# A change to a kernel

A Trainium2 kernel in Tile for eight cores. Each change is traced through the code before it is run; then its result is given, and at the end why.

## The inputs

From the reference program:

~~~python
kernel_name = 'mk_conv_preact_d2_conv_nchw384_ee4bc8'
~~~

The reference program's inputs, by name, type and shape, before any split over the cores:

~~~text
x: bfloat16 [16, 384, 32, 32]
L0_conv_qkv_w: bfloat16 [1152, 384]
L0_conv_proj_w: bfloat16 [384, 384]
L0_conv_proj_b: bfloat16 [384]
L1_conv_Wf: bfloat16 [384, 384]
L1_conv_bf: bfloat16 [384]
L1_conv_Wv: bfloat16 [384, 384]
L1_conv_bv: bfloat16 [384]
L1_conv_Wp: bfloat16 [384, 384]
L1_conv_bp: bfloat16 [384]
L1_conv_sim_alpha: bfloat16 [1]
L1_conv_sim_beta: bfloat16 [1]
~~~

## The kernel

This version passes the check below. Parts that the changes do not touch are left out, as marked.

~~~python
import concourse.bass as bass
import concourse.tile as tile
from concourse import mybir
from concourse.libnrt import (
    PhysicalAddress,
    get_dma_mask_from_physical,
    logical_to_physical_core_id,
)
BF = mybir.dt.bfloat16
F32 = mybir.dt.float32
AF = mybir.ActivationFunctionType
AL = mybir.AluOpType
AX = mybir.AxisListType
ET = mybir.EngineType
CORES = 8
P = 128
C = 384
KT = 3
N = 1024
HN = 512
HD0 = 32
SCALE = HD0 ** -0.5
EPS_GN = 1e-5
EPS2 = 1e-24
ALL = [list(range(CORES))]
def input_shard_spec():
    return {"x": (("core_a", "core_b"), None, None, None)}
def _phys(arm, rank):
    return logical_to_physical_core_id(
        arm.logical - arm.logical % CORES + rank, arm.node_id_4, trn_type="TRN2"
    )
def _bc(ap, axis, n):
    a = ap.unsqueeze(axis)
    shape = list(a.shape)
    shape[axis] = n
    return a.to_broadcast(shape)
class K:
    pass
def kernel(tc, ins, outs):
    nc = tc.nc
    out = outs[0]
    from contextlib import ExitStack
    with ExitStack() as keep, ExitStack() as es:
        _body(tc, nc, ins, out, keep, es)
class Step:
    def __init__(self, fn, pe=0, dve=0, need=0, gap=0, due=None, cols=None):
        self.cols = int(pe * 1.9) if cols is None else cols
        self.fn, self.pe, self.dve, self.need, self.gap, self.due = fn, pe, dve, need, gap, due
class Banks:
    def __init__(self, pool):
        self.pool, self.ids, self.pos = pool, [7], 0
    def use(self, ids):
        self.ids, self.pos = list(ids), 0
    def swap(self, old):
        b = self.ids[self.pos % len(self.ids)]
        rest = [self.ids[(self.pos + 1 + i) % len(self.ids)] for i in range(len(self.ids) - 1)]
        self.use(rest + ([] if old is None else [old]))
        return b
    def _next(self, dtype):
        b = self.ids[self.pos % len(self.ids)]
        self.pos += 1
        w = HN if dtype == F32 else 2 * HN
        return self.pool.tile([P, w], dtype, name=f"b{b}_{w}", offset=b * 2048)
    def full(self, dtype=F32):
        return self._next(dtype)
    def small(self, dtype=F32):
        return self._next(dtype)
class SafeBanks(Banks):
    def __init__(self, pool):
        self.pool = pool
    def _next(self, dtype):
        w = HN if dtype == F32 else 2 * HN
        return self.pool.tile([P, w], dtype, name=f"safe_{w}")
def _body(tc, nc, ins, out, keep, es):
    pool = lambda name, bufs: es.enter_context(tc.sbuf_pool(name=name, bufs=bufs))
    cp = keep.enter_context(tc.sbuf_pool(name="const", bufs=1))
    pp = pool("probs", 4)
    x3 = pool("x3", 3)
    d2 = pool("d2", 2)
    l1 = pool("l1s", 1)
    sp = pool("small", 3)
    psum = es.enter_context(tc.psum_pool(name="ps", bufs=1))
    bk = Banks(psum)
    x = ins["x"]
    hb = nc.sync.partition_id() % 2
    xf = x.rearrange("b (k p) h w -> b p k (h w)", p=P)
    V, A, G, T = nc.vector, nc.scalar, nc.gpsimd, nc.tensor
    g = G
    rounds = []
    for idx, kind in enumerate(("whole", "half", "half")):
        r = K()
        r.idx, r.half, r.safe = idx, kind == "half", False
        r.nch = 1 if r.half else 2
        rounds.append(r)
    last = rounds[-1]
    def load_x(r):
        r.x = x3.tile([P, KT, N], BF, name="x")
        for k in range(KT):
            if r.safe:
                nc.sync.dma_start(
                    r.x[:, k, :],
                    xf[bass.ds(hb * 2 + r.idx, 1), :, k, :].rearrange("b p n -> p (b n)"),
                )
            elif r.half:
                s = 1 + r.idx
                nc.sync.dma_start(r.x[:, k, 0:HN], xf[s, :, k, bass.ds(hb * HN, HN)])
                nc.sync.dma_start(
                    r.x[:, k, HN:N], xf[s, :, k, bass.ds(HN - hb * HN, HN)]
                )
            else:
                nc.sync.dma_start(
                    r.x[:, k, :], xf[bass.ds(hb, 1), :, k, :].rearrange("b p n -> p (b n)")
                )
    load_x(rounds[0])
    wq3 = [d2.tile([P, KT, HN], BF, name="xn1"), d2.tile([P, KT, HN], BF, name="xn1"),
           d2.tile([P, KT, HN], BF, name="f2")]
    wsrc = ins["L0_conv_qkv_w"].rearrange("(t p) c -> p t c", p=P)
    for t in (0, 3, 6, 7, 8, 1, 4, 2, 5):
        nc.sync.dma_start(wq3[t // 3][:, t % 3, 0:C], wsrc[:, t, :])
    names = ("L0_conv_proj_w", "L1_conv_Wf", "L1_conv_Wv", "L1_conv_Wp")
    wn = {}
    for nm, tag in zip(names, ("f", "f", "y", "y")):
        wn[nm] = d2.tile([P, KT, HN], BF, name=tag)
        nc.sync.dma_start(wn[nm][:, :, 0:C], ins[nm].rearrange("(t p) c -> p t c", p=P))
    def vec(nm, eng):
        b = cp.tile([P, KT], BF, name="b_" + nm)
        with nc.allow_non_contiguous_dma(reason="bias vectors"):
            nc.sync.dma_start(b[:], ins[nm].rearrange("(k p) -> p k", p=P))
        f = cp.tile([P, KT], F32, name="f_" + nm)
        eng.tensor_copy(f[:], b[:])
        return f
    ident = cp.tile([P, P], BF, name="ident")
    V.memset(ident[:], 1.0)
# ... lines 134 to 137 left out
    def band(t, pattern, base, mult, width, value):
        V.memset(t, value)
        g.affine_select(
            out=t, in_=t, compare_op=AL.is_ge, fill=0.0, base=base,
            pattern=pattern, channel_multiplier=mult,
        )
        g.affine_select(
            out=t, in_=t, compare_op=AL.is_ge, fill=0.0, base=width - 1 - base,
            pattern=[[-s, n] for s, n in pattern], channel_multiplier=-mult,
        )
    neghalf = cp.tile([P, 32], F32, name="neghalf")
    V.memset(neghalf[:], -0.5)
    ind = cp.tile([P, KT, 32], F32, name="ind")
    band(ind[:], [[P, KT], [-12, 32]], 0, 1, 12, 1.0 / 12.0)
    indT = cp.tile([32, C], F32, name="indT")
    band(indT[:], [[1, C]], 0, -12, 12, 1.0)
    wqkvT = cp.tile([P, KT, 9 * P], BF, name="wqkvT")
    wT = {nm: cp.tile([P, KT, C], BF, name="T_" + nm) for nm in wn}
    pjT, wfT, wvT, wpT = (wT[n] for n in names)
    def tr_w(jobs, act=False):
        ps = bk.full(BF)
        for b, (src, _) in enumerate(jobs):
            for k in range(KT):
                T.transpose(
                    ps[:, b * HN + k * P : b * HN + (k + 1) * P], src[:, k * P : (k + 1) * P], ident[:]
                )
        for b, (_, dst) in enumerate(jobs):
            (A.copy if act else V.tensor_copy)(
                dst, ps[:, b * HN : b * HN + C].rearrange("p (k c) -> p k c", k=KT)
            )
    def tr_qkv(ts, act):
        tr_w([(wq3[t // 3][:, t % 3, 0:C], wqkvT[:, :, t * P : (t + 1) * P]) for t in ts], act)
    def group_aggr(st, nchunk):
        mv = sp.tile([P, KT, 2], F32, name="mv")
        for k in range(KT):
            V.bn_aggr(mv[:, k, :], st[:, k, 0:nchunk, :].rearrange("p n s -> p (n s)"))
        sq = sp.tile([P, KT], F32, name="sq")
        V.tensor_tensor(sq[:], mv[:, :, 0], mv[:, :, 0], op=AL.mult)
        V.tensor_tensor(mv[:, :, 1], mv[:, :, 1], sq[:], op=AL.add)
        return mv
    def group_stats(mv):
        ps = bk.small()
        for k in range(KT):
            T.matmul(
                ps[0:32, 0:2], lhsT=ind[:, k, :], rhs=mv[:, k, :], start=k == 0, stop=k == KT - 1
            )
        gs = sp.tile([32, 2], F32, name="gs")
        V.tensor_copy(gs[:], ps[0:32, 0:2])
        return gs
    def group_rstd(gs, on_pool=True):
        sq = sp.tile([32, 1], F32, name="gsq")
        V.tensor_tensor(sq[:], gs[:, 0:1], gs[:, 0:1], op=AL.mult)
        gr = sp.tile([32, 2], F32, name="gr")
        V.tensor_copy(gr[:, 0:1], gs[:, 0:1])
        va = sp.tile([32, 1], F32, name="va")
        V.scalar_tensor_tensor(va[:], gs[:, 1:2], EPS_GN, sq[:], op0=AL.add, op1=AL.subtract)
        if on_pool:
            g.tensor_tensor(gr[:, 1:2], va[:], neghalf[0:32, 0:1], op=AL.pow)
            return gr
        I32 = mybir.dt.int32
        y = sp.tile([32, 1], F32, name="gy")
        a = sp.tile([32, 1], F32, name="ga")
        V.tensor_scalar(a[:].bitcast(I32), va[:].bitcast(I32), 1, None, op0=AL.logical_shift_right)
        V.tensor_scalar(
            y[:].bitcast(I32), a[:].bitcast(I32), -1.0, float(0x5F3759DF), op0=AL.mult, op1=AL.add
        )
        for it in range(3):
# ... lines 205 to 208 left out
            )
        return gr
    def group_coeffs(gr):
        ps = bk.small()
        for k in range(KT):
            T.matmul(
                ps[:, 2 * k : 2 * k + 2], lhsT=indT[:, k * P : (k + 1) * P], rhs=gr[:],
                start=True, stop=True,
            )
        co = sp.tile([P, KT, 2], F32, name="co")
        V.tensor_copy(co[:], ps[:, 0 : 2 * KT].rearrange("p (k s) -> p k s", k=KT))
        return co
    def bn1(r, k, h):
        if k + h == 0:
            r.st = sp.tile([P, KT, 2, 6], F32, name="st")
        if True:
            V.bn_stats(r.st[:, k, h, :], r.x[:, k, h * HN : (h + 1) * HN])
    def gn1m(r):
        r.mv = group_aggr(r.st, 2)
    def gn1a(r):
        r.gs = group_stats(r.mv)
    def gn1b(r):
        r.gr = group_rstd(r.gs)
    def gn1c(r):
        r.co = group_coeffs(r.gr)
    def xn1(r, k, eng):
        if k == 0:
            r.xn = d2.tile([P, KT, N], BF, name="xn")
        eng.tensor_scalar(
            r.xn[:, k, :], r.x[:, k, :], r.co[:, k, 0:1], r.co[:, k, 1:2],
            op0=AL.subtract, op1=AL.mult,
        )
    def alloc_qkv(r):
        h = "h" if r.half else ""
        pl = d2 if r.half else l1
        r.q = pl.tile([P, KT, r.nch * HN], BF, name="q" + h)
        r.k = x3.tile([P, KT, N], BF, name="k")
        r.v = x3.tile([P, 8, 12, 33], BF, name="v")
        g.memset(r.v[:, :, :, 32:33], 1.0)
        r.on = [None] * r.nch
        r.o = [None] * r.nch
    def qk_proj(r, dst, wt, t, ch, act=False):
        ps = bk.full()
        for k in range(KT):
            T.matmul(
                ps[:], lhsT=wqkvT[:, k, wt * P : (wt + 1) * P],
                rhs=r.xn[:, k, ch * HN : (ch + 1) * HN], start=k == 0, stop=k == KT - 1,
            )
        (A.copy if act else V.tensor_copy)(dst()[:, t, ch * HN : (ch + 1) * HN], ps[:])
    def v_proj(r, mt):
        ps = bk.full()
        for k in range(KT):
            T.matmul(
                ps[:, 0:C], lhsT=r.xn[:, k, mt * P : (mt + 1) * P],
                rhs=wqkvT[:, k, 6 * P : 9 * P], start=k == 0, stop=k == KT - 1,
            )
        V.tensor_copy(r.v[:, mt, :, 0:32], ps[:, 0:C].rearrange("p (h d) -> p h d", h=12))
    FULL = lambda fn, gap=0, due=None: Step(fn, 790, 690, 1, gap, due)
    def qstep(r, t, c):
        return FULL(lambda: qk_proj(r, lambda: r.q, t, t, c), 0, r.first + 24 * t + 96 * c)
    def kstep(r, t, c):
        return FULL(
            lambda: qk_proj(r, lambda: r.k, 3 + t, t, c), 0, r.first + 24 * t + 12 * c
        )
    def vstep(r, m):
        return Step(lambda: v_proj(r, m), 600, 560, 1, 0, r.first + 3 * m + (12 if r.idx == 0 else 4))
    def prep_chain(r):
        c = [Step(lambda: load_x(r), 0, 0, 0, 0)]
        c += [Step(lambda k=k, h=h: bn1(r, k, h), 0, 700, 0, 6 if k + h == 0 else 0) for k in range(KT) for h in range(2)]
        c += [
            Step(lambda: gn1m(r), 0, 600, 0, 0), Step(lambda: gn1a(r), 80, 150, 1, 2),
            Step(lambda: gn1b(r), 0, 250, 0, 0), Step(lambda: gn1c(r), 80, 100, 1, 3),
        ]
        c += [Step(lambda k=k: xn1(r, k, V), 0, 450, 0, 0) for k in range(KT)]
        c += [Step(lambda: alloc_qkv(r))]
        q0 = qstep(r, 0, 0)
        q0.gap = 2
        c += [q0, kstep(r, 0, 0), kstep(r, 0, 1)]
        c += [vstep(r, m) for m in range(8)]
        for t in (1, 2):
            c += [qstep(r, t, 0), kstep(r, t, 0), kstep(r, t, 1)]
        return c
    rcall = cp.tile([P, 16, 12], F32, name="rcall")
    ogrp = K()
    ogrp.n, ogrp.id = 0, None
    def pv(r, ch, gi, m, i, pt, pi):
        if m == 0 and i == 0:
            b = bk.swap(ogrp.id)
            ogrp.id = b
            ogrp.bank = psum.tile([P, HN], F32, name=f"o_ps{b}", offset=b * 2048)
            ogrp.t = ogrp.bank[:, 0:396].rearrange("p (n h d) -> p n h d", n=4, h=3)
        for nt in range(4):
            T.matmul(
                ogrp.t[:, nt, i, :], lhsT=pt[:, pi, nt * P : (nt + 1) * P],
                rhs=r.v[:, m, 3 * gi + i, :], start=m == 0 and i == 0 and nt == 0,
                stop=m == 7, skip_group_check=True,
            )
        if m == 7 and i == 2:
            if gi == 0:
                r.on[ch] = x3.tile([P, 4, C], BF, name="on")
            rc = rcall[:, ogrp.n, :].rearrange("p (n h) -> p n h", n=4)
            ogrp.n += 1
            V.reciprocal(rc, ogrp.t[:, :, :, 32])
            V.tensor_tensor(
                r.on[ch][:, :, gi * 96 : (gi + 1) * 96].rearrange("p n (h d) -> p n h d", h=3),
                ogrp.t[:, :, :, 0:32], _bc(rc, 3, 32), op=AL.mult,
            )
    def warm(n):
        for _ in range(n):
            T.matmul(
                ogrp.bank[:, 396:512], lhsT=ident[:], rhs=wqkvT[:, 0, 0:116], start=False,
                stop=True, skip_group_check=True,
            )
    def o_tr(r, ch, cts, act=False):
        if 0 in cts:
            r.o[ch] = d2.tile([P, KT, HN], BF, name="o")
        ps = bk.full(BF)
        for b, ct in enumerate(cts):
            for nt in range(4):
# ... lines 328 to 330 left out
                )
        n = len(cts)
        (A.copy if act else V.tensor_copy)(
            r.o[ch][:, cts[0] : cts[0] + n, :].rearrange("p c n -> p (c n)"), ps[:, 0 : n * HN]
        )
    def proj_res(r, ch, ot):
        if ot == 0:
            if ch == 0:
                r.x1 = [None] * r.nch
                r.st2 = sp.tile([P, KT, 2, 6], F32, name="st")
            r.x1[ch] = (d2 if ch == 0 else l1).tile([P, KT, HN], BF, name=f"x1_{ch}")
# ... lines 342 to 351 left out
    def bn2(r, ch, ot):
        V.bn_stats(r.st2[:, ot, ch, :], r.x1[ch][:, ot, :])
    def gn2m(r):
        r.mv2 = group_aggr(r.st2, r.nch)
    def gn2a(r):
        r.gs2 = group_stats(r.mv2)
        if r.half:
            gs = r.gs2
            r.peer = sp.tile([32, 2], F32, name="peer")
            with tc.collective(
                replica_groups=ALL, shared_outs=[r.peer[:]], sems=1, alternate_barrier_sems=True
            ) as cc:
                (recv,) = cc.sems
# ... lines 365 to 375 left out
    def gn2b(r):
        gs = r.gs2
        if r.half:
            av = sp.tile([32, 2], F32, name="av")
            V.tensor_tensor(av[:], gs[:], r.peer[:], op=AL.add)
            gs = sp.tile([32, 2], F32, name="gs")
            V.tensor_scalar(gs[:], av[:], 0.5, None, op0=AL.mult)
        r.gr2 = group_rstd(gs, on_pool=r is last)
    def gn2c(r):
        r.co2 = group_coeffs(r.gr2)
    def l1_chain(r, ch, fast=False):
        s = K()
        S = []
        x1 = lambda: r.x1[ch]
        def norm2(k):
            if k == 0:
                s.xn = d2.tile([P, KT, HN], BF, name="xn1")
            V.tensor_scalar(
                s.xn[:, k, :].rearrange("p (f w h) -> p w f h", f=2, w=16),
                x1()[:, k, :].rearrange("p (w f h) -> p w f h", f=2, w=16),
                r.co2[:, k, 0:1], r.co2[:, k, 1:2], op0=AL.subtract, op1=AL.mult,
            )
        def pooled(k):
            if k == 0:
                s.xs = d2.tile([P, KT, 32], F32, name="xs")
                s.xp = d2.tile([P, KT, 32], BF, name="xp")
            v = x1()[:, k, :].rearrange("p (a w f h b) -> p f a h w b", a=4, w=4, f=2, b=4)
            for f in range(2):
                V.tensor_reduce(
                    s.xs[:, k, f * 16 : (f + 1) * 16].rearrange("p (a h) -> p a h", a=4),
                    v[:, f], axis=AX.XY, op=AL.add,
                )
        def pooled2():
            V.tensor_scalar(s.xs[:], s.xs[:], 1.0 / 16.0, None, op0=AL.mult)
            for k in range(KT):
                V.tensor_scalar(
                    s.xs[:, k, :], s.xs[:, k, :], r.co2[:, k, 0:1], r.co2[:, k, 1:2],
                    op0=AL.subtract, op1=AL.mult,
                )
            V.tensor_copy(s.xp[:], s.xs[:])
        def fproj(dt):
            if dt == 0:
                s.f = d2.tile([P, KT, HN], BF, name="f")
                s.f2 = d2.tile([P, KT, HN], BF, name="f2")
# ... lines 420 to 428 left out
            else:
                V.tensor_scalar(s.f[:, dt, :], ps[:], bf_[:, dt : dt + 1], None, op0=AL.add)
                g.tensor_tensor(s.f2[:, dt, :], s.f[:, dt, :], s.f[:, dt, :], op=AL.mult)
        def xtr(g2):
            if g2 == 0:
                s.xT = d2.tile([P, 4, C], BF, name="xT")
            ps = bk.full(BF)
            for b in range(2):
                gi = 2 * g2 + b
                for k in range(KT):
                    T.transpose(
                        ps[:, b * HN + k * P : b * HN + (k + 1) * P],
                        s.xn[:, k, gi * P : (gi + 1) * P], ident[:],
                    )
            (A.copy if fast else V.tensor_copy)(
# ... lines 444 to 446 left out
        def centers():
# ... lines 448 to 454 left out
            s.cen = d2.tile([P, KT, 32], F32, name="cen")
# ... lines 456 to 459 left out
            s.c2 = d2.tile([P, KT, 32], F32, name="c2")
            V.tensor_tensor(s.c2[:], s.cen[:], s.cen[:], op=AL.mult)
        def norms():
            ps = bk.small()
            for k in range(KT):
                T.matmul(
                    ps[0:8, 32:64], lhsT=hm32[:, k, :], rhs=s.c2[:, k, :], start=k == 0, stop=k == KT - 1
                )
            for gi in range(4):
                for k in range(KT):
                    T.matmul(
                        ps[:, gi * 8 : gi * 8 + 8], lhsT=s.f2[:, k, gi * P : (gi + 1) * P],
                        rhs=hmb[:, k, :], start=k == 0, stop=k == KT - 1,
                    )
            s.nq = sp.tile([P, 64], F32, name="nq")
            V.memset(s.nq[:, 32:64], 1.0)
            V.tensor_scalar(s.nq[0:8, 32:64], ps[0:8, 32:64], EPS2, None, op0=AL.max)
            V.tensor_scalar(s.nq[:, 0:32], ps[:, 0:32], EPS2, None, op0=AL.max)
        def newton(it):
            I32 = mybir.dt.int32
            if it == 0:
                s.ny = sp.tile([P, 64], F32, name="ny")
                s.na = sp.tile([P, 64], F32, name="na")
                V.tensor_scalar(
                    s.na[:].bitcast(I32), s.nq[:].bitcast(I32), 1, None, op0=AL.logical_shift_right
                )
                V.tensor_scalar(
# ... lines 487 to 495 left out
        def centers2():
            ps = bk.small()
            for k in range(KT):
                T.matmul(
                    ps[:, k * 32 : k * 32 + 32], lhsT=hmT[:, k * P : (k + 1) * P], rhs=s.rcn,
                    start=True, stop=True,
                )
            cen = d2.tile([P, KT, 2, 16], F32, name="cenn")
# ... lines 504 to 507 left out
            s.cbd = d2.tile([P, KT, 2, 8, 16], BF, name="cbd")
# ... lines 509 to 514 left out
        def sims():
            ps = bk.full()
            for gi in range(4):
                for k in range(KT):
                    T.matmul(
                        ps[:, gi * P : (gi + 1) * P], lhsT=s.f[:, k, gi * P : (gi + 1) * P],
                        rhs=s.cbd[:, k, gi // 2].rearrange("p h m -> p (h m)"),
                        start=k == 0, stop=k == KT - 1,
                    )
            s.sg = d2.tile([P, HN], F32, name="sg")
            V.tensor_tensor(v3(s.sg), v3(ps), _bc(s.rt, 2, 16), op=AL.mult)
        def tanh():
            A.activation(s.sg[:], s.sg[:], AF.Tanh, bias=abh[:, 1:2], scale=abh[:, 0:1])
        def arg1():
            V.tensor_scalar(s.sg[:], s.sg[:], 0.5, 0.5, op0=AL.mult, op1=AL.add)
            s.mx = sp.tile([P, 32], F32, name="mx")
            V.tensor_reduce(s.mx[:], v3(s.sg), axis=AX.X, op=AL.max)
        def arg2():
            s.eq = d2.tile([P, HN], BF, name="eq")
            V.tensor_tensor(v3(s.eq), v3(s.sg), _bc(s.mx[:], 2, 16), op=AL.is_equal)
            s.wr = d2.tile([P, HN], BF, name="wr")
            V.tensor_tensor(v3(s.wr), v3(s.eq), _bc(ramp[:], 1, 32), op=AL.mult)
        def arg3():
            s.wm = sp.tile([P, 32], F32, name="wm")
            V.tensor_reduce(s.wm[:], v3(s.wr), axis=AX.X, op=AL.max)
        def arg4():
            V.tensor_tensor(v3(s.eq), v3(s.wr), _bc(s.wm[:], 2, 16), op=AL.is_equal)
            s.w = d2.tile([P, 4, P], BF, name="w")
            V.tensor_tensor(
                s.w[:].rearrange("p g (h m) -> p (g h) m", m=16), v3(s.eq), _bc(s.mx[:], 2, 16),
                op=AL.mult,
            )
        def wtrans():
            ps = bk.small(BF)
            for gi in range(4):
                T.transpose(ps[:, gi * P : (gi + 1) * P], s.w[:, gi, :], ident[:])
            s.wt = d2.tile([P, HN], BF, name="wt")
            (A.copy if fast else V.tensor_copy)(s.wt[:], ps[:, 0:HN])
        def xagg(cts):
            if 0 in cts:
                s.xa = d2.tile([P, KT, 2 * P], BF, name="xa")
# ... lines 556 to 578 left out
            if len(cts) == 1:
                s1 = sp.tile([P, 2], F32, name="s1")
                V.tensor_scalar(s1[:], ps[:, 256:258], 1.0, None, op0=AL.add)
                s.ri = sp.tile([P, 2], F32, name="ri")
                V.reciprocal(s.ri[:], s1[:])
        def agg(dts):
            if 0 in dts:
                s.abd = d2.tile([P, KT, 2 * P], BF, name="abd")
# ... lines 587 to 599 left out
        def gmat(f):
# ... lines 601 to 608 left out
            s.gs[f] = d2.tile([P, C], BF, name="gs_")
# ... lines 610 to 612 left out
        def outp(ot):
            if ot == 0:
                s.y = d2.tile([P, KT, HN], BF, name="y")
# ... lines 616 to 627 left out
        def sims_f(f):
            if f == 0:
                s.sg = d2.tile([P, HN], F32, name="sg")
                s.eq = d2.tile([P, HN], BF, name="eq")
                s.wr = d2.tile([P, HN], BF, name="wr")
                s.w = d2.tile([P, 4, P], BF, name="w")
                s.wt = d2.tile([P, HN], BF, name="wt")
                s.mx = sp.tile([P, 32], F32, name="mx")
                s.wm = sp.tile([P, 32], F32, name="wm")
                s.xa = d2.tile([P, KT, 2 * P], BF, name="xa")
                s.abd = d2.tile([P, KT, 2 * P], BF, name="abd")
                s.ri = sp.tile([P, 2], F32, name="ri")
# ... lines 640 to 669 left out
        def agg_f(f):
# ... lines 671 to 704 left out
            s1 = sp.tile([P, 1], F32, name="s1f")
# ... lines 706 to 708 left out
        def outp_f(ot):
            if ot == 0:
                s.y = d2.tile([P, KT, HN], BF, name="y")
# ... lines 712 to 747 left out
        S += [Step(lambda: xtr(0), 400, 550, 1, cols=0), Step(lambda: newton(2), 0, 700, 0, 1)]
        S += [Step(lambda: xtr(1), 400, 550, 1, cols=0), Step(lambda: newton(3), 0, 700, 0, 1)]
        S += [Step(centers2, 80, 1000, 1, 1), Step(sims, 800, 600, 1, 2)]
        S += [Step(tanh, 0, 0, 0, 2), Step(arg1, 0, 1200, 0, 2), Step(arg2, 0, 1200, 0, 0)]
        S += [Step(arg3, 0, 600, 0, 0), Step(arg4, 0, 1200, 0, 1)]
        S += [Step(wtrans, 270, 350, 1, 1, cols=0)]
        S += [
            Step(lambda q=q: xagg(q), 280 * len(q), 450 * len(q), 1, cols=512 * len(q))
            for q in ((0, 1), (2,))
        ]
        S += [
            Step(lambda q=q: agg(q), 400 * len(q), 430 * len(q), 1, 1 if 0 in q else 0)
            for q in ((0, 1), (2,))
        ]
        S += [Step(lambda q=q: gmat(q), 600, 550, 1, 1 if q == 0 else 0) for q in range(2)]
        S += [Step(lambda o=o: outp(o), 270, 800, 1, 1 if o == 0 else 0) for o in range(KT)]
        S += [Step(lambda: (send_all if r.safe else send)(r, ch, s))]
        return S
    def send(r, ch, s):
        pieces = [(k, k + 1) for k in range(KT)] if r is last else [(0, KT)]
        lands = [
            nc.dram_tensor(f"land_{r.idx}_{ch}_{a}", [CORES, P, (b - a) * HN], BF) for a, b in pieces
        ]
        of = out.rearrange("b (k p) h w -> b p k (h w)", p=P)
        def dst(rank, a, b):
            pair, half = rank // 2, rank % 2
            if r.half:
                n, c = 4 * pair + 1 + r.idx, half
            else:
                n, c = 4 * pair + half, ch
            return of[n, :, a:b, c * HN : (c + 1) * HN]
        def dst2(par, k):
            n, c = (1 + r.idx, par) if r.half else (par, ch)
            return of[n::4, :, k, c * HN : (c + 1) * HN].rearrange("b p n -> p b n")
        for a, b in pieces:
            nc.sync.dma_start(dst(0, a, b), s.y[:, a:b, :])
        with tc.collective(
            replica_groups=ALL, shared_outs=[t[:, :, :] for t in lands], sems=len(pieces),
            alternate_barrier_sems=True,
        ) as cc:
            for arm in tc.SwitchCoreId([ET.Pool, ET.SP]):
# ... lines 789 to 798 left out
                else:
# ... lines 800 to 804 left out
                    for (a, b), land, recv in zip(pieces, lands, cc.sems):
                        cc.wait_inc(recv, n, acquire=[land[:, :, :]])
                        for k in range(a, b):
                            lk = land[:, :, (k - a) * HN : (k - a + 1) * HN]
                            for par in range(2):
                                q = lk.rearrange("(r two) p n -> two p r n", two=2)[par]
                                d = dst2(par, k)
                                nc.sync.dma_start(
                                    d if par else d[:, 1:, :], q if par else q[:, 1:, :]
                                )
    def send_all(r, ch, s):
        every = gp.tile([P, CORES, KT * HN], BF, name="every")
        with tc.collective(
            replica_groups=ALL, shared_outs=[every[:]], sems=1, alternate_barrier_sems=True
        ) as cc:
            (recv,) = cc.sems
# ... lines 821 to 827 left out
        for k in range(KT):
            nc.sync.dma_start(
                of[r.idx :: 2, :, k, ch * HN : (ch + 1) * HN].rearrange("b p n -> p b n"),
                ev[:, :, k, :],
            )
    def guard_local():
        lo = cp.tile([P, 192], BF, name="lo")
        rc = rcall[:].rearrange("p a b -> p (a b)")
        V.tensor_scalar(lo[:], rc, 1e-30, None, op0=AL.is_ge)
        V.scalar_tensor_tensor(lo[:], rc, 1e20, lo[:], op0=AL.is_le, op1=AL.mult)
        okp = sp.tile([P, 1], F32, name="okp")
        V.tensor_reduce(okp[:], lo[:], axis=AX.X, op=AL.min)
        late_consts.okp = okp
    def guard_exchange():
        ps = bk.small()
        okb = sp.tile([P, 1], BF, name="okb")
        V.tensor_copy(okb[:], late_consts.okp[:])
        T.matmul(ps[0:1, 0:1], lhsT=okb[:], rhs=ones1[:], start=True, stop=True)
        mine = cp.tile([1, 1], F32, name="mine")
        V.tensor_copy(mine[:], ps[0:1, 0:1])
        every = cp.tile([1, CORES, 1], F32, name="evok")
        with tc.collective(
            replica_groups=ALL, shared_outs=[every[:]], sems=1, alternate_barrier_sems=True
        ) as cc:
            (recv,) = cc.sems
# ... lines 853 to 856 left out
        tot = sp.tile([1, 1], F32, name="tot")
        V.tensor_reduce(tot[:], every[:].rearrange("p r f -> p (r f)"), axis=AX.X, op=AL.add)
        bad = cp.tile([1, 1], mybir.dt.int32, name="bad")
        V.tensor_scalar(bad[:], tot[:], -1.0, float(CORES * P), op0=AL.mult, op1=AL.add)
        late_consts.bad = bad
    def safe_attn(r, ch):
        r.on[ch] = x3.tile([P, 4, C], BF, name="on")
        for nt in range(4):
            n0 = ch * HN + nt * P
            for hd in range(12):
                j, t = 32 * (hd % 4), hd // 4
                sps = psum.tile([P, N], F32, name="ssafe")
                for mh in range(2):
                    T.matmul(
                        sps[:, mh * HN : (mh + 1) * HN], lhsT=r.q[j : j + 32, t, n0 : n0 + P],
                        rhs=r.k[j : j + 32, t, mh * HN : (mh + 1) * HN], start=True, stop=True,
                    )
                mx = sp.tile([P, 1], F32, name="smx")
                V.tensor_reduce(mx[:], sps[:], axis=AX.X, op=AL.max)
                nm = sp.tile([P, 1], F32, name="snm")
                V.tensor_scalar(nm[:], mx[:], -SCALE, None, op0=AL.mult)
                pr = pp.tile([P, N], BF, name="psafe")
                A.activation(pr[:], sps[:], AF.Exp, bias=nm[:], scale=SCALE)
                tp = psum.tile([P, N], BF, name="tsafe")
                for m in range(8):
                    T.transpose(tp[:, m * P : (m + 1) * P], pr[:, m * P : (m + 1) * P], ident[:])
                pt = pp.tile([P, N], BF, name="ptsafe")
                A.copy(pt[:], tp[:])
                ops = psum.tile([P, HN], F32, name="osafe")
                for m in range(8):
                    T.matmul(
                        ops[:, 0:33], lhsT=pt[:, m * P : (m + 1) * P], rhs=r.v[:, m, hd, :],
                        start=m == 0, stop=m == 7,
                    )
                rc = sp.tile([P, 1], F32, name="src")
                V.reciprocal(rc[:], ops[:, 32:33])
                V.tensor_scalar(
                    r.on[ch][:, nt, hd * 32 : (hd + 1) * 32], ops[:, 0:32], rc[:], None, op0=AL.mult
                )
    def safe_round(idx):
        r = K()
        r.idx, r.half, r.safe, r.nch, r.first = idx, False, True, 2, 0
        load_x(r)
        for k in range(KT):
# ... lines 901 to 909 left out
        for t in range(KT):
            for c in range(2):
                qk_proj(r, lambda: r.q, t, t, c)
                qk_proj(r, lambda: r.k, 3 + t, t, c)
        for m in range(8):
            v_proj(r, m)
        for ch in range(2):
# ... lines 917 to 926 left out
        for ch in range(2):
            for st in l1_chain(r, ch):
                st.fn()
    r0 = rounds[0]
    from contextlib import ExitStack
    man = ExitStack()
# ... lines 933 to 936 left out
    for k in range(KT):
        for h in range(2):
            bn1(r0, k, h)
    alloc_qkv(r0)
    for ts in ((0, 3), (6, 7), (8, 1), (4,)):
        tr_qkv(ts, True)
    gn1m(r0)
    gn1a(r0)
    gn1b(r0)
    gn1c(r0)
    for k in range(KT):
        xn1(r0, k, V)
    qk_proj(r0, lambda: r0.q, 0, 0, 0, act=True)
    qk_proj(r0, lambda: r0.k, 3, 0, 0)
    late_consts = K()
    hm32 = cp.tile([P, KT, 8], F32, name="hm32")
    hmb = cp.tile([P, KT, 8], BF, name="hmb")
    hmT = cp.tile([8, C], F32, name="hmT")
    ones1 = cp.tile([P, 1], BF, name="ones1")
    ramp = cp.tile([P, 16], BF, name="ramp")
    bvg = cp.tile([P, C], F32, name="bvg")
    abh = cp.tile([P, 2], F32, name="abh")
    ab = cp.tile([P, 2], BF, name="ab")
    with nc.allow_non_contiguous_dma(reason="scalars"):
        nc.sync.dma_start(ab[:, 0:1], ins["L1_conv_sim_alpha"][:].partition_broadcast(P))
        nc.sync.dma_start(ab[:, 1:2], ins["L1_conv_sim_beta"][:].partition_broadcast(P))
    band(hm32[:], [[P, KT], [-48, 8]], 0, 1, 48, 1.0)
    g.tensor_copy(hmb[:], hm32[:])
# ... lines 965 to 973 left out
    def mk_bvg():
        bvbd = d2.tile([P, KT, 8, 16], BF, name="abd")
        for k in range(KT):
            V.tensor_scalar(
                bvbd[:, k], _bc(hmb[:, k, :], 2, 16), bv_[:, k : k + 1], None, op0=AL.mult
            )
        ps = bk.full()
        for k in range(KT):
            T.matmul(
                ps[:, 0:C], lhsT=bvbd[:, k].rearrange("p h m -> p (h m)"), rhs=wpT[:, k, :],
                start=k == 0, stop=k == KT - 1,
            )
        V.tensor_copy(bvg[:], ps[:, 0:C])
    units = []
    for r in rounds:
        r.first = len(units)
        for ch in range(r.nch):
            for gi in range(4):
                for m in range(8):
                    for i in range(3):
                        units.append((r, ch, gi, m, i))
    slots, i = [], 0
    while i < len(units):
        w = 3 if len(slots) % 2 == 0 else 2
        slots.append((i, units[i : i + w]))
        i += w
    chains = []
    class Chain:
        def __init__(self, steps, start, then=None):
            self.steps, self.at, self.then = list(steps), start, then
            if self.steps:
                self.at += self.steps[0].gap
        def take(self, slot):
            st = self.steps.pop(0)
            st.chain = self
            if self.steps:
                self.at = slot + self.steps[0].gap
            return st
    s0 = [kstep(r0, 0, 1)] + [vstep(r0, m) for m in range(8)]
    s0 += [kstep(r0, 1, 0), qstep(r0, 1, 0), kstep(r0, 1, 1)]
    s0 += [Step(lambda: tr_qkv((2, 5), False), 400, 650, 1, cols=0)]
    s0 += [kstep(r0, 2, 0), qstep(r0, 2, 0), kstep(r0, 2, 1)]
    s0 += [qstep(r0, t, 1) for t in range(KT)]
    chains.append(Chain(s0, 0))
    prep = prep_chain(rounds[1])
    c1 = Chain(prep, 1)
    chains.append(c1)
    chains.append(
        Chain(
            [
                Step(
                    lambda js=js: tr_w(
                        [(wn[nm][:, t, 0:C], wT[nm][:, :, t * P : (t + 1) * P]) for nm, t in js]
                    ),
                    400, 650, 1, cols=0,
                )
                for js in zip(*[iter([(nm, t) for nm in names for t in range(KT)])] * 2)
            ]
            + [Step(mk_bvg, 600, 900, 1, 1)],
            12,
        )
    )
    prep = prep_chain(rounds[2])
    for st in prep:
        st.gap += 1 if st.need else 0
    c2 = Chain(prep, 45)
    chains.append(c2)
    def post_steps(r, ch):
        p = [
            Step(lambda c=c: o_tr(r, ch, c), 270 * len(c), 350 * len(c), 1, cols=0)
            for c in ((0, 1), (2,))
        ]
        for ot in range(KT):
            p.append(FULL(lambda ot=ot: proj_res(r, ch, ot), 1 if ot == 0 else 0))
            p.append(Step(lambda ot=ot: bn2(r, ch, ot), 0, 650))
        if ch == r.nch - 1:
            p += [
                Step(lambda: gn2m(r), 0, 600, 0, 0), Step(lambda: gn2a(r), 80, 150, 1, 2),
                Step(lambda: gn2b(r), 0, 400, 0, 3 if r.half else 0),
                Step(lambda: gn2c(r), 80, 100, 1, 3),
            ]
        return p
    pvq = []
    prev_cols = 0
    debt, hold = [0], [-1]
    BUDGET, WARM = (420, 680), 900
    spent_pe = spent_dve = 0.0
    bk.use([5, 7, 6])
    def start_l1(rr):
        for c in range(rr.nch):
            chains.append(Chain(l1_chain(rr, c), cur[0] + 1 + 2 * c))
    def pvs(si):
        n = 0
        while pvq and pvq[0][0] <= si and n < 6:
            a = pvq.pop(0)[1]
            pv(*a)
            n += 1
            rr, ch, gi, m, i = a[:5]
            if m == 7 and i == 2:
                debt[0] += 800
                hold[0] = si
                if gi == 3 and rr is not last:
                    fin = (lambda rr=rr: start_l1(rr)) if ch == rr.nch - 1 else None
                    chains.insert(0, Chain(post_steps(rr, ch), si + 1, then=fin))
                if gi == 2 and rr is last:
                    chains.insert(0, Chain([Step(lambda: o_tr(rr, 0, (0, 1)), 540, 700, 1, cols=0)], si + 2))
    cur = [0]
    for si, (u0, us) in enumerate(slots):
        cur[0] = si
        for c in chains:
            while any(st.due is not None and st.due < u0 + len(us) for st in c.steps):
                c.take(si).fn()
        early = si < 6
        wid = 3 if si % 2 == 0 else 2
        s_ps = psum.tile([P, wid, HN], F32, name=f"s{wid}", offset=(si % 2) * 6144)
        for p, (r, ch, gi, m, i) in enumerate(us):
            hd = 3 * gi + i
            j = hd % 4
            T.matmul(
                s_ps[:, p, :], lhsT=r.k[32 * j : 32 * j + 32, hd // 4, m * P : (m + 1) * P],
                rhs=r.q[32 * j : 32 * j + 32, hd // 4, ch * HN : (ch + 1) * HN], start=True, stop=True,
            )
        pt = pp.tile([P, wid, HN], BF, name=f"p{wid}")
        A.activation(pt[:, 0 : len(us)], s_ps[:, 0 : len(us)], AF.Exp, scale=SCALE)
        lag = 6 if si < 6 else 2
        for p, u in enumerate(us):
            pvq.append((si + lag, (*u, pt, p)))
        cols = used = 0
        spent_pe = max(spent_pe - BUDGET[wid - 2], -900)
        spent_dve = max(spent_dve - (1250 if wid == 3 else 850) + debt[0], -1500)
        debt[0] = 0
        picks = []
        for c in list(chains):
            while (
                c.steps and c.at <= si
                and used + c.steps[0].need <= (1 if hold[0] == si - 1 else 2)
                and (c.steps[0].pe == 0 or spent_pe < (2000 if early else 300))
                and (c.steps[0].dve == 0 or spent_dve < (2000 if early else 600))
            ):
                st = c.take(si)
                picks.append(st)
                used += st.need
                cols += st.cols
                spent_pe += st.pe
                spent_dve += st.dve
        pvs(si)
        for st in picks:
            if st.need:
                st.fn()
        for st in picks:
            if not st.need:
                st.fn()
        for c in list(chains):
            if not c.steps and c.then is not None:
                c.then()
        chains = [c for c in chains if c.steps]
        if si > 8 and cols + prev_cols < WARM:
            add = min(10, (WARM - cols - prev_cols + 115) // 116)
            warm(add)
            cols += 116 * add
        prev_cols = cols
    man.close()
    while pvq:
        pv(*pvq.pop(0)[1])
    rest = [st for c in chains for st in c.steps]
    bk.use([7, 5, 0, 1, 2, 3, 4])
    r = last
    pools, chain = l1_chain(r, 0, fast=True)
    o_tr(r, 0, (2,), act=True)
    r.x1 = [d2.tile([P, KT, HN], BF, name="x1_0")]
    r.st2 = sp.tile([P, KT, 2, 6], F32, name="st")
    pss = []
    for ot in range(KT):
        ps = bk.full()
        pss.append(ps)
        T.matmul(ps[:], lhsT=ident[:], rhs=r.x[:, ot, 0:HN], start=True, stop=False)
        for k in range(2):
            T.matmul(
# ... lines 1152 to 1154 left out
    for ot in range(KT):
        ps = pss[ot]
        T.matmul(
            ps[:], lhsT=pjT[:, 2, ot * P : (ot + 1) * P], rhs=r.o[0][:, 2, :], start=False, stop=True
        )
        A.activation(r.x1[0][:, ot, :], ps[:], AF.Identity, bias=pb[:, ot : ot + 1])
# ... lines 1161 to 1164 left out
    chain = pools + [Step(lambda: gn2b(r)), Step(lambda: gn2c(r)), Step(guard_exchange)] + chain
    while chain or rest:
        for _ in range(3):
            if rest:
# ... lines 1169 to 1171 left out
    bad = nc.values_load(
        late_consts.bad[0:1, 0:1],
        skip_runtime_bounds_check_because="the value is only compared with 0",
    )
    es.close()
    with tc.If(bad != 0):
        with ExitStack() as es2:
            pool = lambda name, bufs: es2.enter_context(tc.sbuf_pool(name=name, bufs=bufs))
            pp, x3, d2, l1 = pool("probs2", 2), pool("x32", 1), pool("d22", 2), pool("l1s2", 1)
            sp, gp = pool("small2", 2), pool("gather", 1)
            psum = es2.enter_context(tc.psum_pool(name="ps2", bufs=1))
            bk = SafeBanks(psum)
            for idx in range(2):
                safe_round(idx)
~~~

## The check

Each version is built for the chip and then run in the instruction-level simulator with its race detector on. The run must end, and the outputs must be finite and agree with the reference within bounds. A version can fail by a data race, a semaphore race, a deadlock, NaN or inf, wrong values, a read of memory that it has not written, or a refusal by the build. The simulator fills memory that was never written with NaN and refuses most reads of bytes that still belong to an earlier tile. Tile gives a tile its slot at its first write; tiles of one tag take their slots in the order in which the code first writes them, while other ready work may be reordered; a deadlock over slots is found when the kernel is built. The race detector takes semaphore waits and drains, with what follows from them, as order. Queue order serves between TensorE's matmuls and transposes, except in the row-tile case below; on another engine it does not order a compute instruction's write after an earlier compute instruction's read, whatever the distance. It also counts as data races, when nothing orders them, two engines on one PSUM bank and 32-partition quadrant, reads included; two matmuls from different row tiles of one tiling mode into one bank and quadrant; and two Pool instructions in which different Q7 cores both read or both write the same 16 partitions, the cores being counted from each operand's start partition. A wait on an engine's compute instruction covers its earlier compute instructions. Most reads of SBUF or PSUM bytes last written under another tensor's name are refused, padding included.

## Change 1, to the kernel above

~~~diff
--- before.py
+++ after.py
@@ -74,7 +74,7 @@
 def _body(tc, nc, ins, out, keep, es):
     pool = lambda name, bufs: es.enter_context(tc.sbuf_pool(name=name, bufs=bufs))
     cp = keep.enter_context(tc.sbuf_pool(name="const", bufs=1))
-    pp = pool("probs", 4)
+    pp = pool("probs", 3)
     x3 = pool("x3", 3)
     d2 = pool("d2", 2)
     l1 = pool("l1s", 1)
@@ -246,6 +246,7 @@
         r.v = x3.tile([P, 8, 12, 33], BF, name="v")
         g.memset(r.v[:, :, :, 32:33], 1.0)
         r.on = [None] * r.nch
+        r.dk, r.dq = None, [None] * r.nch
         r.o = [None] * r.nch
     def qk_proj(r, dst, wt, t, ch, act=False):
         ps = bk.full()
@@ -264,11 +265,13 @@
             )
         V.tensor_copy(r.v[:, mt, :, 0:32], ps[:, 0:C].rearrange("p (h d) -> p h d", h=12))
     FULL = lambda fn, gap=0, due=None: Step(fn, 790, 690, 1, gap, due)
+    lead = lambda r: 16 if r.idx else 0
     def qstep(r, t, c):
-        return FULL(lambda: qk_proj(r, lambda: r.q, t, t, c), 0, r.first + 24 * t + 96 * c)
+        return FULL(lambda: qk_proj(r, lambda: r.q, t, t, c), 0, r.first + 24 * t + 96 * c - lead(r))
     def kstep(r, t, c):
         return FULL(
-            lambda: qk_proj(r, lambda: r.k, 3 + t, t, c), 0, r.first + 24 * t + 12 * c
+            lambda: qk_proj(r, lambda: r.k, 3 + t, t, c), 0,
+            r.first + 24 * t + (16 - lead(r)) * 12 * c // 16 - lead(r)
         )
     def vstep(r, m):
         return Step(lambda: v_proj(r, m), 600, 560, 1, 0, r.first + 3 * m + (12 if r.idx == 0 else 4))
@@ -288,6 +291,25 @@
         for t in (1, 2):
             c += [qstep(r, t, 0), kstep(r, t, 0), kstep(r, t, 1)]
         return c
+    def has_dup(r, ch, gi):
+        return r.idx > 0 or ch > 0 or gi > 1
+    def dup(r, ch, gi):
+        fr = 32 * ((3 * gi + 3) % 4)
+        if r.dk is None:
+            r.dk = d2.tile([P, 3, 2, P], BF, name="dk")
+        if r.dq[ch] is None:
+            r.dq[ch] = d2.tile([P, 3, HN], BF, name="dq")
+        for i in range(3):
+            hd = 3 * gi + i
+            j, t = 32 * (hd % 4), hd // 4
+            nc.sync.dma_start(
+                r.dq[ch][fr : fr + 32, i, :], r.q[j : j + 32, t, ch * HN : (ch + 1) * HN]
+            )
+            if ch == 0 or not has_dup(r, 0, gi):
+                kv = r.k[j : j + 32, t, :].rearrange("p (a m n) -> p a m n", a=2, m=4)
+                nc.sync.dma_start(r.dk[fr : fr + 32, i, :, :], kv[:, :, i + 1, :])
+    def dupstep(r, ch, gi):
+        return Step(lambda: dup(r, ch, gi), 0, 0, 0, 0, r.first + 96 * ch + 24 * gi - 8)
     rcall = cp.tile([P, 16, 12], F32, name="rcall")
     ogrp = K()
     ogrp.n, ogrp.id = 0, None
@@ -992,11 +1014,7 @@
                 for m in range(8):
                     for i in range(3):
                         units.append((r, ch, gi, m, i))
-    slots, i = [], 0
-    while i < len(units):
-        w = 3 if len(slots) % 2 == 0 else 2
-        slots.append((i, units[i : i + w]))
-        i += w
+    slots = [(i, units[i : i + 4]) for i in range(0, len(units), 4)]
     chains = []
     class Chain:
         def __init__(self, steps, start, then=None):
@@ -1012,8 +1030,10 @@
     s0 = [kstep(r0, 0, 1)] + [vstep(r0, m) for m in range(8)]
     s0 += [kstep(r0, 1, 0), qstep(r0, 1, 0), kstep(r0, 1, 1)]
     s0 += [Step(lambda: tr_qkv((2, 5), False), 400, 650, 1, cols=0)]
-    s0 += [kstep(r0, 2, 0), qstep(r0, 2, 0), kstep(r0, 2, 1)]
-    s0 += [qstep(r0, t, 1) for t in range(KT)]
+    s0 += [kstep(r0, 2, 0), qstep(r0, 2, 0), kstep(r0, 2, 1), dupstep(r0, 0, 2), dupstep(r0, 0, 3)]
+    for t in range(KT):
+        s0 += [qstep(r0, t, 1), dupstep(r0, 1, t)]
+    s0 += [dupstep(r0, 1, 3)]
     chains.append(Chain(s0, 0))
     prep = prep_chain(rounds[1])
     c1 = Chain(prep, 1)
@@ -1030,13 +1050,18 @@
                 for js in zip(*[iter([(nm, t) for nm in names for t in range(KT)])] * 2)
             ]
             + [Step(mk_bvg, 600, 900, 1, 1)],
-            12,
+            8,
         )
     )
+    for r in rounds[1:]:
+        ds = [dupstep(r, 0, gi) for gi in range(4)]
+        for st in ds[1:]:
+            st.gap = 6
+        chains.append(Chain(ds, r.first // 4 - 3))
     prep = prep_chain(rounds[2])
     for st in prep:
         st.gap += 1 if st.need else 0
-    c2 = Chain(prep, 45)
+    c2 = Chain(prep, 28)
     chains.append(c2)
     def post_steps(r, ch):
         p = [
@@ -1056,7 +1081,7 @@
     pvq = []
     prev_cols = 0
     debt, hold = [0], [-1]
-    BUDGET, WARM = (420, 680), 900
+    BUDGET, WARM = (820, 1600), 1300
     spent_pe = spent_dve = 0.0
     bk.use([5, 7, 6])
     def start_l1(rr):
@@ -1064,7 +1089,7 @@
             chains.append(Chain(l1_chain(rr, c), cur[0] + 1 + 2 * c))
     def pvs(si):
         n = 0
-        while pvq and pvq[0][0] <= si and n < 6:
+        while pvq and pvq[0][0] <= si and n < 8:
             a = pvq.pop(0)[1]
             pv(*a)
             n += 1
@@ -1083,24 +1108,29 @@
         for c in chains:
             while any(st.due is not None and st.due < u0 + len(us) for st in c.steps):
                 c.take(si).fn()
-        early = si < 6
-        wid = 3 if si % 2 == 0 else 2
-        s_ps = psum.tile([P, wid, HN], F32, name=f"s{wid}", offset=(si % 2) * 6144)
+        early = si < 4
+        s3 = psum.tile([P, 3, HN], F32, name="s3", offset=0)
+        sb = 3 + si % 2
+        s1 = psum.tile([P, HN], F32, name=f"s1_{sb}", offset=sb * 2048)
         for p, (r, ch, gi, m, i) in enumerate(us):
             hd = 3 * gi + i
-            j = hd % 4
-            T.matmul(
-                s_ps[:, p, :], lhsT=r.k[32 * j : 32 * j + 32, hd // 4, m * P : (m + 1) * P],
-                rhs=r.q[32 * j : 32 * j + 32, hd // 4, ch * HN : (ch + 1) * HN], start=True, stop=True,
-            )
-        pt = pp.tile([P, wid, HN], BF, name=f"p{wid}")
-        A.activation(pt[:, 0 : len(us)], s_ps[:, 0 : len(us)], AF.Exp, scale=SCALE)
-        lag = 6 if si < 6 else 2
+            j, t = 32 * (hd % 4), hd // 4
+            ka = r.k[j : j + 32, t, m * P : (m + 1) * P]
+            qa = r.q[j : j + 32, t, ch * HN : (ch + 1) * HN]
+            if p == 3 and has_dup(r, ch, gi):
+                fr = 32 * ((3 * gi + 3) % 4)
+                ka, qa = r.dk[fr : fr + 32, i, m // 4, :], r.dq[ch][fr : fr + 32, i, :]
+            T.matmul(s3[:, p, :] if p < 3 else s1[:], lhsT=ka, rhs=qa, start=True, stop=True)
+        p3 = pp.tile([P, 3, HN], BF, name="p3")
+        A.activation(p3[:], s3[:], AF.Exp, scale=SCALE)
+        p1 = pp.tile([P, 1, HN], BF, name="p1")
+        A.activation(p1[:, 0], s1[:], AF.Exp, scale=SCALE)
+        lag = 2 if si < 3 else 1
         for p, u in enumerate(us):
-            pvq.append((si + lag, (*u, pt, p)))
+            pvq.append((si + lag, (*u, p3, p) if p < 3 else (*u, p1, 0)))
         cols = used = 0
-        spent_pe = max(spent_pe - BUDGET[wid - 2], -900)
-        spent_dve = max(spent_dve - (1250 if wid == 3 else 850) + debt[0], -1500)
+        spent_pe = max(spent_pe - BUDGET[0], -900)
+        spent_dve = max(spent_dve - BUDGET[1] + debt[0], -1500)
         debt[0] = 0
         picks = []
         for c in list(chains):
@@ -1127,7 +1157,7 @@
             if not c.steps and c.then is not None:
                 c.then()
         chains = [c for c in chains if c.steps]
-        if si > 8 and cols + prev_cols < WARM:
+        if si > 5 and cols + prev_cols < WARM:
             add = min(10, (WARM - cols - prev_cols + 115) // 116)
             warm(add)
             cols += 116 * add
~~~

### Trace

1. Hunks in diff order.
 - Pool `probs` goes from 4 to 3 buffers.
 - `alloc_qkv` adds `r.dk` and `r.dq`.
 - `lead` is 16 units for rounds 1 and 2 and 0 for round 0; it moves the due times of `qstep` and `kstep`.
 - `dup` copies q and k heads by DMA into tags `dk` [P,3,2,P] and `dq` [P,3,HN], both in `d2`; `has_dup` and `dupstep` go with it.
 - Slots become 4 units each. `s0` gains dup steps, and two dup chains are added. The weight chain starts at 8 (was 12) and c2 at 28 (was 45).
 - Budgets become 820/1600, WARM 1300, pv limit 8, lag 2 then 1.
 - Scores go to `s3` (banks 0-2) and `s1_3`/`s1_4` (banks 3 and 4). Probabilities go to `p3` and `p1`.

2. Slot shape. Units are 192+96+96 = 384, so there are 96 full slots. A group is 24 units, or 6 slots, so no slot crosses a group. `A.activation(p3[:], s3[:]...)` therefore always finds three written banks, and `s1` always has its fourth unit.

3. Does the fourth unit find the right copy? In slot k of a group it is unit 4k+3:
 - (m,i) = (1,0), (2,1), (3,2), (5,0), (6,1), (7,2).
 - `kv[:, :, i + 1, :]` with a=2, m=4 holds blocks i+1 and i+5: 1 and 5, 2 and 6, 3 and 7.
 - `r.dk[..., i, m // 4, :]` picks exactly those. Shapes [32,2,128] agree on both sides of the DMA.

4. Rows. `fr` is 96, 64, 32, 0 for gi 0 to 3. Group 0 has heads at 0, 32, 64; group 1 at 96, 0, 32; group 2 at 64, 96, 0; group 3 at 32, 64, 96. The copy always sits in the free row group, and both operands start at the same `fr`. Partitions are shifted by DMA, whose dim 0 is a plain run of 32 partitions.

5. Who writes dk for round 0? Groups 0 and 1 of ch 0 have no copy and read `r.k` directly (`has_dup` false). `if ch == 0 or not has_dup(r, 0, gi)` writes dk for those groups at ch 1; groups 2 and 3 are written at ch 0 and kept. Every read row has a writer, and each `dq[ch]` is filled for each group that reads it.

6. Is a dup traced before its q or k? Group 1 needs t=0,1, group 2 needs t=1,2, group 3 needs t=2.
 - Round 1 (first=192): q and k of t=0 are due 176, so done by slot 44; dup 0 is available at slot 45.
 - t=1 is due 200, so done by slot 50; dup 1 comes at slot 51 (gap 6).
 - t=2 is due 224, so done by slot 56; dup 2 comes at slot 57, dup 3 at 63.
 - The reads start at slots 48, 54, 60 and 66, all later. Round 2 has the same offsets.
 - In round 0, chain order places k(2,1) before both ch 0 dups, and each `qstep(r0,t,1)` before `dupstep(r0,1,t)`.

7. Does pv find v in round 0, now that the lag is 2? The due times alone do not force it (v0 is due 12, but pv runs at slot 2), so the picks must be run.
 - Slot 0: `hold[0] == si - 1` holds (-1), limit 1: k(0,1).
 - Slots 1, 2, 3, early: v0 v1, v2 v3, v4 v5.
 - Slot 4: spent_pe = 1110-820 = 290, under 300: v6. Slot 5: 70: v7.
 - pvs pops: slot 2 m≤1, slot 3 m≤2, slot 4 eight units m≤5, slot 5 m≤6, slot 6 m=7. Each v was traced in the slot before or earlier, so all are present.
 - Rounds 1 and 2: a unit at 4k+3 is popped in slot k+1, where dues below first+4k+8 have run; v is due at 3m+4 ≤ 4k+7.

8. Three buffers of `p3`: slot 3 takes slot 0's (read in pvs(2)), slot 4 takes slot 1's (pvs(3)), slot 5 takes slot 2's (pvs(4), limit 8 exactly enough). Later the lag is 1. No new tile waits for a reader traced after it.

9. PSUM. Could different row tiles meet in one bank? The Trainium skill's PSUM page warns that software must keep different row tiles of TensorE off one bank at the same time. In a slot the four matmuls use four banks. The next slot writes bank 0 from another row tile, but the exp reading `s3` stands between: it waits for the earlier matmul, and the next write waits for it. `s1` repeats after two slots, again with an exp between. Banks 5, 6, 7 stay with `bk` and `ogrp`.

10. Tags `dk` and `dq`, two buffers each. Round 1's dq (slot 45) takes that of r0 ch 0, last read at slot 23. Round 2's dk and dq (slot 69) take buffers last read at slot 47. Closed by program order.

11. Space per partition: probs falls from 4*(3072+2048)=20480 to 3*(3072+1024)=12288; dk and dq add 2*(1536+3072)=9216. Growth is 1024 bytes; the total cannot be formed.

12. Weight chain: is pjT traced before `proj_res` of r0 ch 0 (about slot 26)? Running the picks, s0 takes about one projection a slot to slot 12, c1 pauses until slot 16, and tr_w runs two each at slots 14 and 15, one each at 16 and 17. The proj weight is complete at slot 14. `mk_bvg` follows before any l1 chain begins.

13. Last round's early `o_tr`: group 2 ends in pvs(90), so its chain may run at 92. It is first in the list; spent_pe is at most about 1099-820, under 300, and the 800 of debt is absorbed in slot 91. It is picked before slot 95, so `r.o[0]` exists for the tail.

14. Earlier c2: tag `xn` gives round 2 the buffer of round 0, last read at slot 12. Tags `x`, `k` and `v` have three buffers for three rounds. `st` and `co` rotate over uses that have ended.

15. Could tail tiles block? The last `x1_0` takes round 0's buffer. `norm2` and `pooled` of r0 ch 0 read it, and perhaps the left-out `outp`. Chain r0 ch 0 starts in the late fifties and precedes ch 1 and round 1 in the list, with nearly 40 slots of 1600 against gaps of some 20 to 30. It should end in the loop, but the left-out step lists stop an exact count.

16. Forecast: no certain fault was found. The riskiest new access is the fourth score's read of dk and dq, closed by the due offsets of step 6 and the index match of step 3. What remains is the slot order in the tail (a possible deadlock) and the unsummed 1 KiB. A pass is expected.

Verdict before the run: it passes the check (chance of passing: 73 in 100).

### Result

The version passed the check.

## Why change 1 passed

A near version read memory that it had not written, or went out of bounds:

~~~text
concourse.bass_interp.WorkerFailure: Worker process crashed during simulation: 1 (exit code 1), 2 (exit code 1), 3 (exit code 1), 4 (exit code 1), 5 (exit code 1), 6 (exit code 1), 7 (exit code 1), 8 (exit code 1)
Worker 1 raised RuntimeError: Attempt to read data for sbuf tensor k_964 (id: 101) accessed memory that's uninitialized
(The other workers' errors are in this exception's `raised`, and on stderr.)
~~~

From that version to this one:

~~~diff
--- before.py
+++ after.py
@@ -266,9 +266,11 @@
         V.tensor_copy(r.v[:, mt, :, 0:32], ps[:, 0:C].rearrange("p (h d) -> p h d", h=12))
     FULL = lambda fn, gap=0, due=None: Step(fn, 790, 690, 1, gap, due)
+    lead = lambda r: 16 if r.idx else 0
     def qstep(r, t, c):
-        return FULL(lambda: qk_proj(r, lambda: r.q, t, t, c), 0, r.first + 24 * t + 96 * c)
+        return FULL(lambda: qk_proj(r, lambda: r.q, t, t, c), 0, r.first + 24 * t + 96 * c - lead(r))
     def kstep(r, t, c):
         return FULL(
-            lambda: qk_proj(r, lambda: r.k, 3 + t, t, c), 0, r.first + 24 * t + 12 * c
+            lambda: qk_proj(r, lambda: r.k, 3 + t, t, c), 0,
+            r.first + 24 * t + (16 - lead(r)) * 12 * c // 16 - lead(r)
         )
     def vstep(r, m):
@@ -1052,6 +1054,9 @@
         )
     )
-    for r, at in ((rounds[1], 25), (rounds[2], 49)):
-        chains.append(Chain([dupstep(r, 0, gi) for gi in range(4)], at))
+    for r in rounds[1:]:
+        ds = [dupstep(r, 0, gi) for gi in range(4)]
+        for st in ds[1:]:
+            st.gap = 6
+        chains.append(Chain(ds, r.first // 4 - 3))
     prep = prep_chain(rounds[2])
     for st in prep:
~~~

The change could most easily break where `dup` reads q and k. Tile takes dependencies in traced order, so a DMA traced before the projection that fills its source has no writer to wait for. That rule comes from the code's trace order and the message.

In the near version the four dups of round 1 formed one chain from slot 25 with gap 0 and zero cost, so slot 25 takes all of them. Hand-running the picks, `c1` has then traced only `t=0` and v 0 to 6; `kstep` for `t=1` and `t=2` comes later, while groups 1 to 3 need those rows. The message reports uninitialized `k_964`. It names neither reader nor round. The score matmuls read `r.k` only in slots where the due times have already traced its projections, so the reader is a dup, and round 1's dups of groups 1 to 3 are the first that are traced too early.

Here `st.gap = 6` and start `r.first // 4 - 3` put round 1's dups at slots 45, 51, 57 and 63. `lead` makes q and k, both halves, due at 176, 200 and 224: slots 44, 50 and 56. Each copy follows its sources, and the scores read it from slots 48, 54, 60 and 66. Without `lead`, `t=0` would be due at 192 or 204, after dup 0's 184. Round 2 repeats this 24 slots later.

On a chip. No chip run of this version is shown, and a pass in the simulator leaves that open.

The trace in hindsight. Step 6 decided it: it recounts the projection slots 44, 50, 56 against dups at 45, 51, 57, 63, the very order the near version lacked. 

The pass settles two doubts left open: the 1024-byte growth of step 11 fits, and the tail slot order of step 15 does not deadlock. Step 15 rested on left-out step lists and a rough "late fifties"; step 11 could not form the total.

To carry over. When copies are scheduled by slot in their own chain, compute for each group the latest slot that traces every projection it reads, both halves of k included, and check that the copy's earliest start and its due time come after it.
